# Key norms for the score bound moved into the query phase with a four-slot key ring, and per-tile load semaphores in two layernorm phases

A Trainium2 kernel in raw Bass, reviewed for correctness before it was run.

## The reference

~~~python
import numpy as np
import jax
import jax.numpy as jnp
def _softmax(x, axis=-1):
    return jax.nn.softmax(x, axis=axis)
def _gelu(x):
    return jax.nn.gelu(x, approximate=True)
def _silu(x):
    return jax.nn.silu(x)
def _sigmoid(x):
    return jax.nn.sigmoid(x)
def _layernorm(x, axis=-1, eps=1e-05):
    m = jnp.mean(x, axis=axis, keepdims=True)
    v = jnp.var(x, axis=axis, keepdims=True)
    return (x - m) / jnp.sqrt(v + eps)
def _scatter_add(tgt, idx, src, axis=0):
    return tgt.at[idx].add(src)
def _segment_sum(src, seg, n):
    return jax.ops.segment_sum(src, seg, n)
kernel_name = 'mk_perceiver_d1_seqx_r4_887c45'
def setup_inputs(seed: int=0):
    np.random.seed(seed)
    _w = jnp.asarray
    def _rec_inputs():
        import jax
        import jax.numpy as jnp
        _rk = jax.random.key(seed)
        x = -0.0003929 + 0.9999 * jax.random.normal(jax.random.fold_in(_rk, 1), (16, 64, 1024), jnp.float32)
        _lenS = 64 - jax.random.randint(jax.random.fold_in(_rk, 7), (16,), 0, max(1, 64 // 4) + 1, jnp.int32)
        _lenS2 = 1601 - jax.random.randint(jax.random.fold_in(_rk, 8), (16,), 0, max(1, 1601 // 4) + 1, jnp.int32)
        _ctx_1024P = jax.random.normal(jax.random.fold_in(_rk, 11), (16, 16, 256), jnp.float32)
        _ctx_1024c = jax.random.dirichlet(jax.random.fold_in(_rk, 511), 0.3 * jnp.ones((16,), jnp.float32), (16, 1601))
        _ctx_1024t = jnp.einsum('bsk,bkd->bsd', _ctx_1024c, _ctx_1024P)
        _ctx_1024t = _ctx_1024t * jax.lax.rsqrt(jnp.mean(jnp.square(_ctx_1024t)) + 1e-12) * 0.953939
        ctx_1024 = -1.39393e-06 + 0.999914 * (_ctx_1024t + 0.3 * jax.random.normal(jax.random.fold_in(_rk, 611), (16, 1601, 256), jnp.float32))
        _validS = jnp.arange(64)[None, :] < _lenS[:, None]
        _validS2 = jnp.arange(1601)[None, :] < _lenS2[:, None]
        _causal = jnp.tril(jnp.ones((64, 64), dtype=bool))
        mask_SxS2_ff0 = jnp.where(jnp.ones((64, 1601), dtype=bool), 0.0, -1000000000.0).astype(jnp.float32)
        return (x, ctx_1024, mask_SxS2_ff0)
    x, ctx_1024, mask_SxS2_ff0 = _rec_inputs()
    def _L0_xattn_setup():
        import math
        import jax, jax.numpy as jnp
        import numpy as np
        N_HEADS = 32
        N_KV_HEADS = 8
        N_REP = N_HEADS // N_KV_HEADS
        HEAD_DIM = 1024 // N_HEADS
        key = jax.random.key(seed)
        kq, kk, kv = jax.random.split(key, 3)
        B, S, T = (2, 512, 512)
        q = jax.random.normal(kq, (B, S, N_HEADS * HEAD_DIM), dtype=jnp.float32)
        k = jax.random.normal(kk, (B, T, N_KV_HEADS * HEAD_DIM), dtype=jnp.float32)
        v = jax.random.normal(kv, (B, T, N_KV_HEADS * HEAD_DIM), dtype=jnp.float32)
        mask = jnp.zeros((S, T), dtype=jnp.float32)
        return {'q': q, 'k': k, 'v': v, 'start_pos': 0, 'mask': mask}
    _L0_xattn_all = _L0_xattn_setup()
    _L0_xattn_in = {k: v for k, v in _L0_xattn_all.items() if k in ()}
    del _L0_xattn_all
    def _L0_attn_setup():
        import jax, jax.numpy as jnp
        import numpy as np
        K_FACTOR = 0.5
        key = jax.random.key(seed)
        k1, k2, k3, k4 = jax.random.split(key, 4)
        B, S, H, I = (1, 512, 1024, 2752)
        x = jax.random.normal(k1, (B, S, H), dtype=jnp.float32)
        w_gate = jax.random.normal(k2, (I, H), dtype=jnp.float32) * 0.02
        w_up = jax.random.normal(k3, (I, H), dtype=jnp.float32) * 0.02
        w_down = jax.random.normal(k4, (H, I), dtype=jnp.float32) * 0.02
        return {'x': x, 'w_gate': w_gate, 'w_up': w_up, 'w_down': w_down}
    _L0_attn_all = _L0_attn_setup()
    _L0_attn_in = {k: v for k, v in _L0_attn_all.items() if k in ('w_gate', 'w_up', 'w_down')}
    del _L0_attn_all
    def _L0_ffn_setup():
        import jax, jax.numpy as jnp
        import numpy as np
        B_, S, D = (4, 1024, 1024)
        E, R, O = (8, 16, 1024)
        TOP_K = 2
        SCALING = 8.0 / R
        key = jax.random.key(seed)
        ks = jax.random.split(key, 5)
        x = jax.random.normal(ks[0], (B_, S, D), dtype=jnp.float32)
        router_w = jax.random.normal(ks[1], (E, D), dtype=jnp.float32) * (1.0 / np.sqrt(D))
        router_b = jax.random.normal(ks[2], (E,), dtype=jnp.float32) * 0.01
        A = jax.random.normal(ks[3], (E, R, D), dtype=jnp.float32) * (1.0 / np.sqrt(D))
        Bm = jax.random.normal(ks[4], (E, O, R), dtype=jnp.float32) * 0.02
        return {'x': x, 'router_w': router_w, 'router_b': router_b, 'A': A, 'Bm': Bm}
    _L0_ffn_all = _L0_ffn_setup()
    _L0_ffn_in = {k: v for k, v in _L0_ffn_all.items() if k in ('router_w', 'router_b', 'A', 'Bm')}
    del _L0_ffn_all
    return {'x': x, 'ctx_1024': ctx_1024, 'mask_SxS2_ff0': mask_SxS2_ff0, 'L0_attn_w_gate': _L0_attn_in['w_gate'], 'L0_attn_w_up': _L0_attn_in['w_up'], 'L0_attn_w_down': _L0_attn_in['w_down'], 'L0_ffn_router_w': _L0_ffn_in['router_w'], 'L0_ffn_router_b': _L0_ffn_in['router_b'], 'L0_ffn_A': _L0_ffn_in['A'], 'L0_ffn_Bm': _L0_ffn_in['Bm']}
def reference(x, ctx_1024, mask_SxS2_ff0, L0_attn_w_gate, L0_attn_w_up, L0_attn_w_down, L0_ffn_router_w, L0_ffn_router_b, L0_ffn_A, L0_ffn_Bm):
    import jax
    import jax.numpy as jnp
    def _L0_xattn_ref(q, k, v, start_pos, mask):
        import math
        import jax, jax.numpy as jnp
        import numpy as np
        N_HEADS = 32
        N_KV_HEADS = 8
        N_REP = N_HEADS // N_KV_HEADS
        HEAD_DIM = 1024 // N_HEADS
        b, s, _ = q.shape
        t = k.shape[1]
        xq = q.reshape(b, s, N_KV_HEADS, N_REP, HEAD_DIM)
        xk = k.reshape(b, t, N_KV_HEADS, HEAD_DIM)
        xv = v.reshape(b, t, N_KV_HEADS, HEAD_DIM)
        scores = jnp.einsum('bsgrd,btgd->bgrst', xq, xk) / math.sqrt(HEAD_DIM)
        scores = scores + mask
        probs = jax.nn.softmax(scores.astype(jnp.float32), axis=-1).astype(q.dtype)
        out = jnp.einsum('bgrst,btgd->bsgrd', probs, xv)
        return out.reshape(b, s, N_HEADS * HEAD_DIM)
    def _L0_attn_ref(x, w_gate, w_up, w_down):
        import jax, jax.numpy as jnp
        import numpy as np
        K_FACTOR = 0.5
        s = jax.nn.silu(jnp.einsum('bsh,ih->bsi', x, w_gate))
        B, S, I = s.shape
        k = int(K_FACTOR * I)
        _, idx = jax.lax.top_k(-jnp.abs(s), k)
        flat = s.reshape(B * S, I)
        rows = jnp.arange(B * S)[:, None]
        flat = flat.at[rows, idx.reshape(B * S, k)].set(0.0)
        s = flat.reshape(B, S, I)
        s = s * jnp.einsum('bsh,ih->bsi', x, w_up)
        return jnp.einsum('bsi,hi->bsh', s, w_down)
    def _L0_ffn_ref(x, router_w, router_b, A, Bm):
        import jax, jax.numpy as jnp
        import numpy as np
        B_, S, D = (4, 1024, 1024)
        E, R, O = (8, 16, 1024)
        TOP_K = 2
        SCALING = 8.0 / R
        flat = x.reshape(-1, x.shape[-1])
        N = flat.shape[0]
        logits = flat @ router_w.T + router_b
        probs = jax.nn.softmax(logits, axis=-1)
        topv, topi = jax.lax.top_k(probs, TOP_K)
        gates = topv / jnp.sum(topv, axis=-1, keepdims=True)
        w = jnp.zeros((N, E), dtype=flat.dtype).at[jnp.arange(N)[:, None], topi].add(gates)
        h = jnp.einsum('nd,erd->ner', flat, A)
        hw = h * w[:, :, None]
        out = jnp.einsum('ner,eor->no', hw, Bm) * SCALING
        return out.reshape(*x.shape[:-1], O)
    x = x + _L0_xattn_ref(_layernorm(x, axis=-1), ctx_1024, ctx_1024, 0, mask_SxS2_ff0)
    x = x + _L0_attn_ref(_layernorm(x, axis=-1), L0_attn_w_gate, L0_attn_w_up, L0_attn_w_down)
    x = x + _L0_ffn_ref(_layernorm(x, axis=-1), L0_ffn_router_w, L0_ffn_router_b, L0_ffn_A, L0_ffn_Bm)
    return x
_drawn_inputs = setup_inputs
def setup_inputs(seed=0):
    import zlib
    import numpy as np
    out = dict(_drawn_inputs(seed))
    spreads = {'mask_SxS2_ff0': (0.0, 0.8)}
    factors = {'L0_ffn_router_w': 2.84, 'L0_ffn_router_b': 8.0}
    for name, (base, spread) in spreads.items():
        noise = np.random.default_rng([zlib.crc32(name.encode()), seed]).standard_normal(out[name].shape)
        drawn = base * np.exp(spread * noise) if base else spread * noise
        out[name] = jnp.asarray(drawn.astype(out[name].dtype))
    for name, factor in factors.items():
        out[name] = (out[name] * factor).astype(out[name].dtype)
    return out
~~~

## The kernel before

This version passed the check below.

Parts that the change does not touch are left out, as marked.

~~~python
from contextlib import ExitStack
import numpy as np
import concourse.bass as bass
import concourse.mybir as mybir
F32 = mybir.dt.float32
F32R = mybir.dt.float32r
BF16 = mybir.dt.bfloat16
I32 = mybir.dt.int32
ALU = mybir.AluOpType
ACT = mybir.ActivationFunctionType
AX = mybir.AxisListType
B, S, D = 16, 64, 1024
T, HD = 1601, 32
NH, NG = 32, 8
I = 2752
KEEP_OUT = I // 2
E, R = 8, 16
TOK = B * S
P = 128
TILES = TOK // P
DK = D // P
EPS = 1e-5
BOUND_MOST = 40.0
MASK_MOST = 64.0
FMAX = 3.0e38
TC = (T + P - 1) // P
TLAST = T - (TC - 1) * P
HALF_G = NG // 2
HALF_Q = NH // 2 * S
NJ = 344
NCH = I // NJ
IC = (I + P - 1) // P
ILAST = I - (IC - 1) * P
GROUP = 4
# ... lines 35 to 39 left out
def places(nc, ctx, phase):
# ... lines 41 to 45 left out
    def sb(name, shape, dt):
        return ctx.enter_context(nc.sbuf_tensor(f"{phase}_{name}", shape, dt))
    def ps(name, shape):
        return ctx.enter_context(nc.psum_tensor(f"{phase}_{name}", shape, F32))
    def sem(name):
        sems.append(nc.alloc_semaphore(f"{phase}_{name}"))
        return sems[-1]
    return sb, ps, sem
class LayerNorm:
    def __init__(self, nc, ctx, name):
        sem = places(nc, ctx, name)[2]
        self.stats = ctx.enter_context(nc.sbuf_tensor(name + "_stats", [P, 2, 6], F32))
        self.mv = ctx.enter_context(nc.sbuf_tensor(name + "_mv", [P, 2], F32))
        self.sd = ctx.enter_context(nc.sbuf_tensor(name + "_sd", [P, 1], F32))
        self.rs = ctx.enter_context(nc.sbuf_tensor(name + "_rs", [P, 1], F32))
# ... lines 61 to 63 left out
    STEPS = 4
    def vector(self, dve, x, out, n, gain, out_ready):
# ... lines 66 to 70 left out
        dve.wait_ge(self.steps_done, n * self.STEPS + 2)
        dve.tensor_scalar(self.mv[:, 1:2], self.mv[:, 1:2], EPS, None, ALU.add).then_inc(self.var_ready, 1)
        dve.wait_ge(self.sd_ready, n + 1)
        dve.reciprocal(self.rs[:, :], self.sd[:, :]).then_inc(self.steps_done, 1)
        dve.wait_ge(self.steps_done, n * self.STEPS + 3)
        dve.tensor_scalar(self.rs[:, :], self.rs[:, :], gain, None, ALU.mult).then_inc(self.steps_done, 1)
        dve.wait_ge(self.steps_done, n * self.STEPS + 4)
        dve.tensor_scalar(out, x, self.mv[:, 0:1], self.rs[:, 0:1], ALU.subtract, ALU.mult).then_inc(out_ready, 1)
    def scalar(self, act, n):
        act.wait_ge(self.var_ready, n + 1)
        act.activation(self.sd[:, :], self.mv[:, 1:2], ACT.Sqrt).then_inc(self.sd_ready, 1)
def query_stacks(nc, x, qstack, q_norms):
    with ExitStack() as ctx:
        sb, ps, sem = places(nc, ctx, "queries")
        xt = sb("xt", [P, 2, D], F32)
        q = sb("q", [P, 2, D], F32)
        q3 = sb("q3", [P, NH, 3, HD], F32)
        stack = sb("stack", [3 * HD, 2, 2, NH, S], F32R)
        eye = sb("eye", [P, P], F32)
        bank = [ps(f"qT{i}", [P, 512]) for i in range(2)]
        ln = LayerNorm(nc, ctx, "ln1")
        eye_ready = sem("eye_ready")
        x_full = [sem(f"x_full{j}") for j in range(2)]
        x_used = sem("x_used")
        q_ready = sem("q_ready")
        q3_ready = sem("q3_ready")
        squared = sem("squared")
        normed = sem("normed")
        turned = sem("turned")
        hi_done = sem("hi_done")
        lo_done = sem("lo_done")
        stored = [sem(f"stored{j}") for j in range(2)]
        BLK = NH // 4
        block = ctx.enter_context(nc.Block())
        @block.sync
        def _(sp):
            for it in range(TILES // 2):
                for j in range(2):
                    sp.wait_ge(q_ready, it * 2)
                    sp.dma_start(xt[:, j, :], x[(it * 2 + j) * P:(it * 2 + j + 1) * P, :]).then_inc(x_full[j], 16)
                for j in range(2):
                    sp.wait_ge(lo_done, (it * 2 + j + 1) * BLK)
                    for b in range(2):
                        sp.dma_start(qstack[(it * 2 + j) * 2 + b],
                                     stack[:, j, b].rearrange("p h s -> p (h s)").bitcast(F32)).then_inc(stored[j], 16)
            for j in range(2):
                sp.wait_ge(stored[j], 16 * TILES)
        @block.gpsimd
        def _(pool):
            identity(pool, eye[:, :], eye_ready)
        @block.vector
        def _(dve):
            for it in range(TILES // 2):
                for j in range(2):
                    t = it * 2 + j
                    dve.wait_ge(x_full[j], (it + 1) * 16)
                    dve.wait_ge(turned, t * BLK)
                    if t >= 2:
                        dve.wait_ge(normed, t - 1)
                    ln.vector(dve, xt[:, j, :], q[:, j, :], t, HD ** -0.5, q_ready)
                    dve.wait_ge(q_ready, t + 1)
                    for r in range(3):
                        last = dve.tensor_copy(q3[:, :, r, :], q[:, j, :].rearrange("p (h d) -> p h d", d=HD))
                    last.then_inc(q3_ready, 1)
                    dve.wait_ge(q3_ready, t + 1)
                    dve.tensor_tensor(q[:, j, :], q[:, j, :], q[:, j, :], ALU.mult).then_inc(squared, 1)
                    dve.wait_ge(squared, t + 1)
                    dve.tensor_reduce(q_norms[:, t * NH:(t + 1) * NH], q[:, j, :].rearrange("p (h d) -> p h d", d=HD),
                                      AX.X, ALU.add).then_inc(normed, 1)
                    for n in range(BLK):
                        dve.wait_ge(hi_done, t * BLK + n + 1)
                        lo = stack[2 * HD:, j, :, 4 * n:4 * n + 4, :]
                        src = bank[n % 2][2 * HD:3 * HD, :].rearrange("p (h b s) -> p b h s", b=2, s=S)
                        for b in range(2):
                            last = dve.tensor_tensor(lo[:, b], src[:, b], lo[:, b].bitcast(F32), ALU.subtract)
                        last.then_inc(lo_done, 1)
        @block.scalar
        def _(act):
            for it in range(TILES // 2):
                for j in range(2):
                    t = it * 2 + j
                    ln.scalar(act, t)
                    act.wait_ge(stored[j], it * 32)
                    for n in range(BLK):
                        act.wait_ge(turned, t * BLK + n + 1)
                        src = bank[n % 2][0:3 * HD, :].rearrange("p (h b s) -> p b h s", b=2, s=S)
# ... lines 157 to 175 left out
def attention(nc, x, ctx_nat, ctx_t, mask, qstack, shifts, x1):
    with ExitStack() as ctx:
        sb, ps, sem = places(nc, ctx, "attn")
        SPLIT = 3 * HD
        ROWS = SPLIT + 2
        TE = T + T % 2
# ... lines 182 to 236 left out
        STEPS = 2 * TC
        STACK = 7 * 16
        MAX_AT = {2 * m: m for m in range(8)}
        SHIFT_AT, TURN_AT = 17, 15
# ... lines 241 to 268 left out
        def _(sp):
            for s in start_at_one:
                sp.sem_inc(s)
            for r in range(2):
                sp.dma_start(mask2[r * S:(r + 1) * S, :], mask).then_inc(mask_full, 16)
            for u in range(2):
                load_kraw(sp, 0, u)
# ... lines 276 to 282 left out
            def unit(b, u, last):
# ... lines 284 to 289 left out
                if u == 0:
                    sp.wait_ge(x_added, b + 1)
                    sp.dma_start(xr[:, :], x[bass.ds(b * S, S), :]).then_inc(xr_full, 16)
                if not last:
                    sp.wait_ge(khi_done, n + 3)
# ... lines 295 to 302 left out
                if u == 1:
                    sp.wait_ge(x_added, b + 2)
                    sp.dma_start(x1[bass.ds(b * S, S), :], xo[:, :]).then_inc(x1_stored, 16)
            with sp.Fori(0, B - 1) as b:
                for u in range(2):
# ... lines 308 to 355 left out
        def _(dve):
# ... lines 357 to 371 left out
            def row_max(n, m):
                dve.wait_ge(rows_ready, n * 8 + m + 1)
                if m == 0:
                    dve.wait_ge(neg_ready, n)
                dve.sem_inc(past_wait[0])
                dve.tensor_tensor_reduce(junk[:, :], row_scores[:, 0:T], mask2[:, :], 1.0, -FMAX,
                                         ALU.add, ALU.max, maxima[:, m:m + 1]).then_inc(max_done, 1)
            def negate(n, b, u):
                dve.wait_ge(maxT_ready, n + 1)
                dve.wait_ge(shift_stored, n * 16)
                dve.tensor_scalar(neg[:, 0, :], maxT[0:8, :], -1.0, None, ALU.mult).then_inc(neg_hi, 1)
                dve.wait_ge(neg_hi, n + 1)
                dve.scalar_tensor_tensor(neg[:, 1, :], maxT[0:8, :], -1.0, neg[:, 0, :].bitcast(F32),
                                         ALU.mult, ALU.subtract).then_inc(neg_ready, 1)
            def normalise(n, b, u, p):
                m = n * 2 + p
# ... lines 388 to 400 left out
                if u == 1 and p == 1:
                    dve.wait_ge(o_normed, m + 2)
                    dve.wait_ge(xr_full, (b + 1) * 16)
                    dve.tensor_tensor(xo[:, :], xo[:, :], xr[:, :], ALU.add).then_inc(x_added, 1)
            round_keys(0, 0, 0)
            for p in range(2):
# ... lines 407 to 455 left out
        def _(pe):
# ... lines 457 to 468 left out
            def turn_maxima(n, outputs_turned):
                pe.wait_ge(max_done, n * 8 + 8)
                pe.wait_ge(o_normed, outputs_turned + 1)
                pe.wait_ge(neg_ready, n)
                pe.sem_inc(past_wait[1])
                pe.transpose(maxT, maxima[:, :], eye[:, :]).then_inc(maxT_ready, 1)
            def score(n, b, u, k):
# ... lines 476 to 502 left out
            def turn_output(n, p, maxima_turned):
                pe.wait_ge(o_copied, n * 2 + p + 2)
                pe.wait_ge(neg_ready, maxima_turned)
                pe.wait_ge(o_normed, n * 2 + p + 1)
                pe.sem_inc(past_wait[1])
                for j in range(2):
                    for h in range(2):
# ... lines 510 to 528 left out
                        turn_output(n, 0, n + 1)
                    if more and k == SHIFT_AT:
                        turn_maxima(n + 1, n * 2 + 1)
                turn_output(n, 1, n + 2 if more else n + 1)
            with pe.Fori(0, B - 1) as b:
                for u in range(2):
                    unit(b, u, False)
            for u in range(2):
                unit(B - 1, u, True)
def score_bound(nc, x_bound, ctx_nat, mask, bound, bounded):
    with ExitStack() as ctx:
        sb, ps, sem = places(nc, ctx, "bound")
        kn = sb("kn", [P, 2, TC, NG, HD], F32)
        k2 = sb("k2", [P, B, TC, NG], F32)
        mk = sb("mk", [P, T], F32)
        most = sb("most", [P, 3], F32)
        all_most = sb("all_most", [P, 3], F32)
        low = sb("low", [P, 1], F32)
        prod = sb("prod", [P, 1], F32)
        ok = sb("ok", [P, 2], F32)
        k_full = [sem(f"k_full{j}") for j in range(2)]
        mk_full = sem("mk_full")
        squared = sem("squared")
        summed = sem("summed")
        step = sem("step")
        reduced = sem("reduced")
        prod_ready = sem("prod_ready")
        bound_ready = sem("bound_ready")
        block = ctx.enter_context(nc.Block())
        @block.sync
        def _(sp):
            sp.dma_start(mk[0:S, :], mask).then_inc(mk_full, 16)
            sp.sem_inc(summed, 2)
            with sp.Fori(0, B // 2) as it:
                for j in range(2):
                    b = it * 2 + j
                    sp.wait_ge(summed, b + 1)
                    v = ctx_nat[bass.ds(b, 1)]
                    kj = kn[:, j].rearrange("p c g d -> p c (g d)")
                    sp.dma_start(kj[:, 0:TC - 1, :], v[:, 0:(TC - 1) * P].rearrange("o (c p) d -> p (o c) d", p=P)
                                 ).then_inc(k_full[j], 16)
                    sp.dma_start(kj[0:TLAST, TC - 1, :], v[:, (TC - 1) * P:T].rearrange("o p d -> (o p) d")
                                 ).then_inc(k_full[j], 16)
        @block.scalar
        def _(act):
            for b in range(B):
                j = b % 2
                act.wait_ge(k_full[j], (b // 2 + 1) * 32)
                act.activation(kn[:, j, 0:TC - 1], kn[:, j, 0:TC - 1], ACT.Square)
                act.activation(kn[0:TLAST, j, TC - 1], kn[0:TLAST, j, TC - 1], ACT.Square).then_inc(squared, 1)
            act.wait_ge(prod_ready, 1)
            act.activation(bound, prod[:, :], ACT.Sqrt).then_inc(bound_ready, 1)
        @block.vector
        def _(dve):
            dve.memset(k2[:, :, :, :], 0.0).then_inc(step, 1)
            dve.memset(most[:, :], 0.0).then_inc(step, 1)
            dve.wait_ge(step, 2)
            for b in range(B):
                j = b % 2
                dve.wait_ge(squared, b + 1)
                dve.tensor_reduce(k2[:, b, 0:TC - 1, :], kn[:, j, 0:TC - 1], AX.X, ALU.add)
                dve.tensor_reduce(k2[0:TLAST, b, TC - 1, :], kn[0:TLAST, j, TC - 1], AX.X, ALU.add
                                  ).then_inc(summed, 1)
            dve.wait_ge(summed, B + 2)
            dve.wait_ge(mk_full, 16)
            dve.tensor_reduce(most[:, 1:2], k2[:, :, :, :].rearrange("p b c g -> p (b c g)"), AX.X,
                              ALU.max).then_inc(step, 1)
            dve.tensor_reduce(most[:, 0:1], x_bound, AX.X, ALU.max).then_inc(step, 1)
            dve.tensor_reduce(low[0:S, :], mk[0:S, :], AX.X, ALU.max).then_inc(step, 1)
            dve.wait_ge(step, 5)
            dve.scalar_tensor_tensor(most[0:S, 2:3], low[0:S, :], -1.0, low[0:S, :], ALU.mult,
                                     ALU.max).then_inc(step, 1)
            dve.wait_ge(reduced, 1)
            dve.tensor_tensor(prod[:, :], all_most[:, 0:1], all_most[:, 1:2], ALU.mult).then_inc(step, 1)
            dve.tensor_scalar(ok[:, 0:1], all_most[:, 2:3], MASK_MOST, None, ALU.is_le).then_inc(step, 1)
            dve.wait_ge(step, 8)
            dve.scalar_tensor_tensor(bounded, prod[:, :], BOUND_MOST ** 2, ok[:, 0:1], ALU.is_le,
                                     ALU.mult).then_inc(step, 1)
            dve.tensor_scalar(prod[:, :], prod[:, :], 1.001, None, ALU.mult).then_inc(prod_ready, 1)
            dve.wait_ge(bound_ready, 1)
        @block.gpsimd
        def _(pool):
            pool.wait_ge(step, 6)
            pool.partition_all_reduce(all_most[:, :], most[:, :], P, bass.bass_isa.ReduceOp.max).then_inc(reduced, 1)
def attention_bounded(nc, x, ctx_nat, ctx_t, mask, bound, qstack, x1):
    with ExitStack() as ctx:
        sb, ps, sem = places(nc, ctx, "fast")
        SPLIT = 3 * HD
        SLOTS = 4
        AHEAD = 3
        kraw = sb("kraw", [P, 2, T], F32)
        khi = sb("khi", [P, T], F32R)
# ... lines 621 to 662 left out
        F_SLOT, F_ACC, F_ONE = SLOTS, 2, 1
        starts = ((mask_added, F_SLOT), (exp_done, F_SLOT), (pv_done, F_SLOT), (o_copied, F_ACC),
                  (o_turned, F_ONE), (o_normed, F_ONE), (x_added, F_ONE), (x1_stored, F_ONE))
        STEPS = 2 * TC
        STACK = 7 * 16
        COPY_AT, TURN_AT, NORM_AT = 1, 3, 6
# ... lines 669 to 704 left out
        def _(sp):
            for s, value in starts:
                sp.sem_inc(s, value)
            sp.dma_start(mask_s[:, :], mask).then_inc(mask_full, 16)
            for u in range(2):
                load_kraw(sp, 0, u)
# ... lines 711 to 716 left out
            def store(b):
                sp.wait_ge(x_added, b + 1 + F_ONE)
                sp.dma_start(x1[bass.ds(b * S, S), :], xo[:, :]).then_inc(x1_stored, 16)
            def unit(b, u, first, last):
                n = b * 2 + u
# ... lines 722 to 726 left out
                if u == 0:
                    if not first:
                        store(b - 1)
                    sp.dma_start(xr[:, :], x[bass.ds(b * S, S), :]).then_inc(xr_full, 16)
                if not last:
                    sp.wait_ge(khi_done, n + 3)
# ... lines 733 to 740 left out
        def _(pool):
# ... lines 742 to 748 left out
            def augment(n, b, u):
                pool.wait_ge(vraw_full[u], (b + 1) * 32)
                pool.sem_inc(past_wait[2])
                vr = vraw[:, u].rearrange("p c (g d) -> p c g d", d=HD)
                for c in range(TC - 1):
                    pool.tensor_copy(vaug[:, u, c, :, 0:HD], vr[:, c])
                pool.tensor_copy(vaug[0:TLAST, u, TC - 1, :, 0:HD], vr[0:TLAST, TC - 1]).then_inc(vaug_done, 1)
            split_low(0, 0)
            augment(0, 0, 0)
# ... lines 758 to 772 left out
        def _(dve):
            dve.wait_ge(mask_full, 16)
            dve.tensor_reduce(row_most[:, :], mask_s[:, :], AX.X, ALU.max).then_inc(mask_step, 1)
            dve.wait_ge(mask_step, 1)
            dve.tensor_scalar(mask_s[:, :], mask_s[:, :], row_most[:, 0:1], bound[0:S, :], ALU.subtract,
# ... lines 778 to 792 left out
            def add_mask(n, u, k):
# ... lines 794 to 797 left out
                dve.tensor_tensor(masked[0:rows(c), j, :].rearrange("p (h s) -> p h s", s=S),
                                  scores[0:rows(c), j, :].rearrange("p (h s) -> p h s", s=S), m,
                                  ALU.add).then_inc(mask_added, 1)
            def normalise(b, u, p):
                m = (b * 2 + u) * 2 + p
# ... lines 803 to 815 left out
                if u == 1 and p == 1:
                    dve.wait_ge(o_normed, m + 1 + F_ONE)
                    dve.wait_ge(xr_full, (b + 1) * 16)
                    dve.tensor_tensor(xo[:, :], xo[:, :], xr[:, :], ALU.add).then_inc(x_added, 1)
            def unit(b, u, first, last):
                n = b * 2 + u
# ... lines 822 to 830 left out
            KEYS_AT = 13
# ... lines 832 to 854 left out
        def _(pe):
# ... lines 856 to 888 left out
            def turn_output(b, u, p):
                m = (b * 2 + u) * 2 + p
                pe.wait_ge(o_copied, m + 1 + F_ACC)
                pe.wait_ge(o_normed, m + F_ONE)
                pe.sem_inc(past_wait[1])
                for h in range(2):
                    for q in range(2):
# ... lines 896 to 913 left out
def transposed_split(nc, x1, z_hi, z_lo):
    with ExitStack() as ctx:
        sb, ps, sem = places(nc, ctx, "z")
        xt = sb("xt2", [P, TILES, D], F32)
        z = sb("z", [P, 2, D], F32)
        eye = sb("eye", [P, P], F32)
        bank = [ps(f"zT{i}", [P, 4, P]) for i in range(2)]
        ln = LayerNorm(nc, ctx, "ln2")
        eye_ready = sem("eye_ready")
        x_full = sem("x2_full")
        z_ready = sem("z_ready")
        turned = sem("z_turned")
        hi_done = sem("z_hi_done")
        lo_done = sem("z_lo_done")
        block = ctx.enter_context(nc.Block())
        @block.sync
        def _(sp):
            for t in range(TILES):
                sp.dma_start(xt[:, t, :], x1[t * P:(t + 1) * P, :]).then_inc(x_full, 16)
                sp.wait_ge(x_full, 16 * (t + 1))
        @block.gpsimd
        def _(pool):
            identity(pool, eye[:, :], eye_ready)
        @block.vector
        def _(dve):
            for t in range(TILES):
                dve.wait_ge(x_full, 16 * (t + 1))
                if t >= 2:
                    dve.wait_ge(turned, 2 * (t - 1))
                ln.vector(dve, xt[:, t, :], z[:, t % 2, :], t, 1.0, z_ready)
                for h in range(2):
                    dve.wait_ge(hi_done, 2 * t + h + 1)
                    ks, ts = slice(4 * h, 4 * h + 4), slice(t * P, (t + 1) * P)
                    dve.tensor_tensor(z_lo[:, ks, ts], bank[h][:, :, :], z_hi[:, ks, ts].bitcast(F32),
                                      ALU.subtract).then_inc(lo_done, 1)
        @block.scalar
# ... lines 950 to 967 left out
class Search:
    ROUNDS = 32
    STEPS = 7
# ... lines 971 to 991 left out
    MINE = GROUP // 2
# ... lines 993 to 1001 left out
    def scalar_round(self, act, n):
        act.wait_ge(self.cand_ready, n + 1)
        for t in range(self.MINE, GROUP):
            last = act.activation(self.below[:, t, :], self.mag[:, t, :], ACT.Sign,
                                  bias=self.cand[:, t:t + 1].bitcast(F32), scale=-1.0,
                                  accum_out=self.count[:, t:t + 1])
        last.then_inc(self.summed, 1)
    def vector(self, dve):
        top = float(1 << 30)
# ... lines 1011 to 1017 left out
        with dve.Fori(0, self.ROUNDS) as n:
# ... lines 1019 to 1024 left out
            dve.wait_ge(self.counted, n + 1)
            dve.wait_ge(self.summed, n + 1)
            dve.tensor_tensor(self.fewer[:, :], self.count[:, :], self.limit[:, :],
                              ALU.is_lt).then_inc(self.step_done, 1)
            dve.wait_ge(self.step_done, base + 1)
            dve.tensor_tensor(self.taken[:, :], self.fewer[:, :], self.bitf[:, :],
                              ALU.mult).then_inc(self.step_done, 1)
            dve.wait_ge(self.step_done, base + 2)
            dve.tensor_scalar(self.bitf[:, :], self.bitf[:, :], 0.5, None, ALU.mult).then_inc(self.step_done, 1)
            dve.tensor_tensor(self.thr, self.thr, self.taken[:, :], ALU.bitwise_or).then_inc(self.step_done, 1)
            dve.wait_ge(self.step_done, base + 3)
# ... lines 1036 to 1040 left out
    def settle(self, dve):
# ... lines 1042 to 1048 left out
        dve.tensor_scalar(self.need[:, a], self.count[:, a], -1.0, float(KEEP_OUT), ALU.mult,
                          ALU.add).then_inc(self.settled, 1)
        dve.wait_ge(self.settled, 2)
        dve.tensor_scalar(self.short[:, m], self.upto[:, m], KEEP_OUT - 0.5, None, ALU.is_lt).then_inc(self.settled, 1)
        dve.tensor_tensor(self.count[:, m], self.count[:, m], self.upto[:, m], ALU.subtract).then_inc(self.settled, 1)
        dve.wait_ge(self.settled, 4)
        dve.tensor_scalar(self.count[:, m], self.count[:, m], float(I), None, ALU.add).then_inc(self.settled, 1)
        dve.tensor_copy(self.taken[:, m], self.short[:, m]).then_inc(self.settled, 1)
        dve.wait_ge(self.settled, 6)
        dve.tensor_tensor(self.thr[:, m], self.thr[:, m], self.taken[:, m], ALU.add).then_inc(self.settled, 1)
        dve.tensor_tensor(self.upto[:, m], self.upto[:, m], self.count[:, m], ALU.subtract).then_inc(self.settled, 1)
        dve.wait_ge(self.settled, 8)
        dve.tensor_tensor(self.upto[:, m], self.upto[:, m], self.short[:, m], ALU.mult).then_inc(self.settled, 1)
        dve.wait_ge(self.settled, 9)
        dve.tensor_tensor(self.count[:, m], self.count[:, m], self.upto[:, m], ALU.add).then_inc(self.settled, 1)
        dve.wait_ge(self.settled, 10)
        dve.tensor_scalar(self.need[:, m], self.count[:, m], -1.0, float(KEEP_OUT), ALU.mult,
                          ALU.add).then_inc(self.settled, 1)
def project(nc, name, w, z_hi, z_lo, out, search=None):
    with ExitStack() as ctx:
        sb, ps, sem = places(nc, ctx, name)
        BANKS = TILES
# ... lines 1071 to 1086 left out
        def _(sp):
            def load(n):
                sp.wait_ge(lo_done, n)
                sp.dma_start(raw[:, :, :].rearrange("p k c -> p (k c)"),
                             w[bass.ds(n, 1)].rearrange("o p c -> (o p) c")).then_inc(raw_full, 16)
            def store(n):
                sp.wait_ge(copied, (n + 2) * TILES + 1)
# ... lines 1094 to 1106 left out
        def _(pool):
            def split(n, j, first):
                pool.wait_ge(raw_full, (n + 1) * 16)
                if not first:
                    pool.wait_ge(product_done, (n - 1) * TILES + 1)
                pool.sem_inc(past_wait)
                pool.tensor_copy(hi[:, j], raw[:, :, :]).then_inc(hi_done, 1)
                pool.wait_ge(hi_done, n + 1)
# ... lines 1115 to 1153 left out
def kept_rows(nc, group, s_in, u_in, thr, need, h_hi, h_lo):
    with ExitStack() as ctx:
# ... lines 1156 to 1174 left out
        QUADS = (IC + 3) // 4
# ... lines 1176 to 1198 left out
        def _(dve):
# ... lines 1200 to 1209 left out
            for t in range(GROUP):
# ... lines 1211 to 1216 left out
                dve.tensor_tensor_scan(rank[:, :], equal[:, :], equal[:, :], 0.0, ALU.add,
                                       ALU.max).then_inc(step_done, 1)
                dve.wait_ge(step_done, 3 * t + 2)
                dve.scalar_tensor_tensor(equal[:, :], rank[:, :], need[:, t:t + 1], equal[:, :],
                                         ALU.is_gt, ALU.mult).then_inc(step_done, 1)
                dve.wait_ge(step_done, 3 * t + 3)
                dve.scalar_tensor_tensor(equal[:, :], mag[:, :], v, equal[:, :],
                                         ALU.is_gt, ALU.add).then_inc(keep_done, 1)
                dve.wait_ge(keep_done, t + 1)
                dve.wait_ge(product_ready, t + 1)
                dve.tensor_tensor(ux[:, t % 2], ux[:, t % 2], equal[:, :], ALU.mult).then_inc(h_ready, 1)
                if t >= 1:
                    lows(t - 1)
# ... lines 1230 to 1260 left out
def down(nc, group, w_down, h_hi, h_lo, x1, x2, search=None):
    with ExitStack() as ctx:
        sb, ps, sem = places(nc, ctx, f"down{group}")
        RAWS = 3
# ... lines 1265 to 1280 left out
        def _(sp):
# ... lines 1282 to 1292 left out
            for t in range(GROUP):
                sp.wait_ge(added, t + 1)
                sp.dma_start(x2[r + t * P:r + (t + 1) * P, :], xin[:, t, :]).then_inc(stored, 16)
            sp.wait_ge(stored, 16 * GROUP)
        def round_high(copy, eng, k):
# ... lines 1298 to 1321 left out
        def _(dve):
# ... lines 1323 to 1329 left out
            for t in range(GROUP):
                dve.tensor_tensor(xin[:, t, :], acc[:, t, :], xin[:, t, :], ALU.add).then_inc(added, 1)
        @block.tensor
        def _(pe):
# ... lines 1334 to 1343 left out
def mixture(nc, x2, router_wt, router_b, a_t, b_t, out):
    with ExitStack() as ctx:
        sb, ps, sem = places(nc, ctx, "mix")
        ER = E * R
# ... lines 1348 to 1367 left out
        zbank = [ps(f"z3T{i}", [P, 4, P]) for i in range(2)]
        hbank = ps("hbank", [P, 512])
        tbank = ps("tbank", [P, 512])
        obank = ps("obank", [P, 2, D])
        ln = LayerNorm(nc, ctx, "ln3")
        eye_ready = sem("eye_ready")
        early_ready = sem("early_ready")
        w_full = sem("w3_full")
        bias_full = sem("bias_full")
        x_full = sem("x3_full")
        z_ready = sem("z3_ready")
        turned = sem("z3_turned")
        zt_ready = sem("zt3_ready")
        h_ready = sem("h3_ready")
        h_copied = sem("h3_copied")
        step = sem("gate_step")
        gate_ready = sem("gate_ready")
        exp_ready = sem("exp_ready")
        hw_ready = sem("hw_ready")
        hw_turned = sem("hw_turned")
        hwt_ready = sem("hwt_ready")
        out_ready = sem("out_ready")
        added = sem("out_added")
        stored = sem("out_stored")
        wide = lambda a: a.unsqueeze(2).broadcast_to([P, TILES, E])
        block = ctx.enter_context(nc.Block())
        @block.sync
        def _(sp):
            sp.dma_start(bias[:, :], router_b.broadcast_to([P, E])).then_inc(bias_full, 16)
            for t in range(TILES):
                sp.dma_start(xt[:, t, :], x2[t * P:(t + 1) * P, :]).then_inc(x_full, 16)
                sp.wait_ge(x_full, 16 * (t + 1))
            for t in range(TILES):
                sp.wait_ge(added, t + 1)
                sp.dma_start(out[t * P:(t + 1) * P, :], xt[:, t, :]).then_inc(stored, 16)
            sp.wait_ge(stored, 16 * TILES)
        @block.gpsimd
        def _(pool):
            identity(pool, eye[:, :], eye_ready)
            for e in range(E):
                last = pool.memset(early[:, :, e], float(E - e))
# ... lines 1409 to 1423 left out
            for t in range(TILES):
                act.wait_ge(hw_turned, t + 1)
                if t >= 2:
                    act.wait_ge(out_ready, t - 1)
                act.copy(hwt[:, t % 2, :], tbank[:, (t % 2) * P:(t % 2 + 1) * P]).then_inc(hwt_ready, 1)
        @block.vector
        def _(dve):
            dve.wait_ge(bias_full, 16)
            for t in range(TILES):
                dve.wait_ge(x_full, 16 * (t + 1))
                if t >= 2:
                    dve.wait_ge(turned, 2 * (t - 1))
                ln.vector(dve, xt[:, t, :], z[:, t % 2, :], t, 1.0, z_ready)
                dve.wait_ge(h_ready, t + 1)
                dve.tensor_tensor(left[:, 0, t, :], hbank[:, (t % 2) * 256:(t % 2) * 256 + E], bias[:, :], ALU.add)
                dve.tensor_copy(h[:, t, :], hbank[:, (t % 2) * 256 + E:(t % 2) * 256 + E + ER]).then_inc(h_copied, 1)
            dve.wait_ge(h_copied, TILES)
            dve.wait_ge(early_ready, 1)
            for r in range(2):
                dve.tensor_reduce(top[:, r, :], left[:, r], AX.X, ALU.max).then_inc(step, 1)
                dve.wait_ge(step, 6 * r + 1)
                dve.tensor_tensor(is_top[:, :, :], left[:, r], wide(top[:, r, :]), ALU.is_equal).then_inc(step, 1)
                dve.wait_ge(step, 6 * r + 2)
                dve.tensor_tensor(is_top[:, :, :], is_top[:, :, :], early[:, :, :], ALU.mult).then_inc(step, 1)
                dve.wait_ge(step, 6 * r + 3)
                dve.tensor_reduce(key[:, :], is_top[:, :, :], AX.X, ALU.max).then_inc(step, 1)
                dve.wait_ge(step, 6 * r + 4)
                dve.tensor_tensor(first[:, r], is_top[:, :, :], wide(key[:, :]), ALU.is_equal).then_inc(step, 1)
                dve.wait_ge(step, 6 * r + 5)
                if r == 0:
                    dve.scalar_tensor_tensor(left[:, 1], first[:, 0], -FMAX, left[:, 0],
                                             ALU.mult, ALU.add).then_inc(step, 1)
                    dve.wait_ge(step, 6)
            dve.tensor_tensor(diff[:, :], top[:, 1, :], top[:, 0, :], ALU.subtract).then_inc(gate_ready, 1)
            dve.wait_ge(exp_ready, 1)
            dve.tensor_scalar(total[:, :], gate[:, 1, :], 1.0, None, ALU.add).then_inc(step, 1)
            dve.wait_ge(step, 12)
            dve.reciprocal(gate[:, 0, :], total[:, :]).then_inc(step, 1)
            dve.wait_ge(step, 13)
            dve.tensor_tensor(gate[:, 1, :], gate[:, 1, :], gate[:, 0, :], ALU.mult).then_inc(step, 1)
            dve.wait_ge(step, 14)
            for r in range(2):
                dve.tensor_tensor(first[:, r], first[:, r], wide(gate[:, r, :]), ALU.mult).then_inc(step, 1)
            dve.wait_ge(step, 16)
            dve.tensor_tensor(wts[:, :, :], first[:, 0], first[:, 1], ALU.add).then_inc(step, 1)
            dve.wait_ge(step, 17)
            def weight(t):
                if t >= 2:
                    dve.wait_ge(hw_turned, t - 1)
                dve.scalar_tensor_tensor(hw[:, t % 2, :].rearrange("p (e r) -> p e r", r=R),
                                         h[:, t, :].rearrange("p (e r) -> p e r", r=R), 8.0 / R,
                                         wts[:, t, :].unsqueeze(2).broadcast_to([P, E, R]),
                                         ALU.mult, ALU.mult).then_inc(hw_ready, 1)
            weight(0)
            for t in range(TILES):
                if t + 1 < TILES:
                    weight(t + 1)
                dve.wait_ge(out_ready, t + 1)
                dve.tensor_tensor(xt[:, t, :], obank[:, t % 2, :], xt[:, t, :], ALU.add).then_inc(added, 1)
        @block.tensor
        def _(pe):
# ... lines 1485 to 1514 left out
def program(nc, x, ctx_nat, ctx_t, mask, w_gate, w_up, w_down, router_wt, router_b, a_t, b_t, out):
    qstack = nc.dram_tensor("qstack", [B, 3 * HD, NH * S], F32, kind="Internal").ap()
    shifts = nc.dram_tensor("shifts", [2, 2, HALF_Q], F32, kind="Internal").ap()
    x1 = nc.dram_tensor("x1", [TOK, D], F32, kind="Internal").ap()
    x2 = nc.dram_tensor("x2", [TOK, D], F32, kind="Internal").ap()
    s = nc.dram_tensor("s", [TOK, I], F32, kind="Internal").ap()
    u = nc.dram_tensor("u", [TOK, I], F32, kind="Internal").ap()
    with ExitStack() as ctx:
        sb = places(nc, ctx, "scores")[0]
        q_norms = sb("q_norms", [P, TILES * NH], F32)
        bound = sb("bound", [P, 1], F32)
        bounded = sb("bounded", [P, 1], I32)
        query_stacks(nc, x, qstack, q_norms)
        score_bound(nc, q_norms[:, :], ctx_nat, mask, bound[:, :], bounded[:, :])
        small = nc.values_load(bounded[0:1, 0:1], min_val=0, max_val=1)
        with nc.If(small > 0):
            attention_bounded(nc, x, ctx_nat, ctx_t, mask, bound, qstack, x1)
        with nc.Else():
            attention(nc, x, ctx_nat, ctx_t, mask, qstack, shifts, x1)
    with nc.sbuf_tensor("thr", [P, GROUP], I32) as thr, nc.sbuf_tensor("need", [P, GROUP], F32) as need:
        search = (s, thr[:, :], need[:, :])
        with nc.sbuf_tensor("z_hi", [P, DK, TOK], F32R) as z_hi, \
                nc.sbuf_tensor("z_lo", [P, DK, TOK], F32R) as z_lo:
# ... lines 1538 to 1540 left out
        with nc.sbuf_tensor("h_hi", [P, IC, GROUP * P], F32R) as h_hi, \
                nc.sbuf_tensor("h_lo", [P, IC, GROUP * P], F32R) as h_lo:
# ... lines 1543 to 1547 left out
def kernel(x, ctx_1024, mask_SxS2_ff0, L0_attn_w_gate, L0_attn_w_up, L0_attn_w_down,
# ... lines 1549 to 1571 left out
    ins = [nc.dram_tensor(name, a.shape, F32, kind="ExternalInput").ap() for name, a in arrays.items()]
    out = nc.dram_tensor("out", [TOK, D], F32, kind="ExternalOutput").ap()
# ... lines 1574 to 1577 left out
~~~

## The change

The score bound needs the squared norm of every key head. This version computes those norms during `query_stacks`, where GpSimd is otherwise idle: SP streams the context through four SBUF slots, GpSimd squares in place, and VectorE sums into `k_norms` between its own query steps. `score_bound` is then left with only the maxima and the final test. In `transposed_split` and `mixture`, each token tile gets its own load semaphore so that all eight loads can be in flight together.

~~~diff
--- before.py
+++ after.py
@@ -78,9 +78,9 @@
         dve.tensor_scalar(out, x, self.mv[:, 0:1], self.rs[:, 0:1], ALU.subtract, ALU.mult).then_inc(out_ready, 1)
     def scalar(self, act, n):
         act.wait_ge(self.var_ready, n + 1)
         act.activation(self.sd[:, :], self.mv[:, 1:2], ACT.Sqrt).then_inc(self.sd_ready, 1)
-def query_stacks(nc, x, qstack, q_norms):
+def query_stacks(nc, x, ctx_nat, qstack, q_norms, k_norms):
     with ExitStack() as ctx:
         sb, ps, sem = places(nc, ctx, "queries")
         xt = sb("xt", [P, 2, D], F32)
         q = sb("q", [P, 2, D], F32)
@@ -88,9 +88,15 @@
         stack = sb("stack", [3 * HD, 2, 2, NH, S], F32R)
         eye = sb("eye", [P, P], F32)
         bank = [ps(f"qT{i}", [P, 512]) for i in range(2)]
         ln = LayerNorm(nc, ctx, "ln1")
+        KSLOTS = 4
+        kn = sb("kn", [P, KSLOTS, TC, NG, HD], F32)
         eye_ready = sem("eye_ready")
+        k_full = [sem(f"k_full{j}") for j in range(KSLOTS)]
+        k_squared = sem("k_squared")
+        k_summed = sem("k_summed")
+        k_cleared = sem("k_cleared")
         x_full = [sem(f"x_full{j}") for j in range(2)]
         x_used = sem("x_used")
         q_ready = sem("q_ready")
         q3_ready = sem("q3_ready")
@@ -103,13 +109,29 @@
         BLK = NH // 4
         block = ctx.enter_context(nc.Block())
         @block.sync
         def _(sp):
+            def load_keys(b):
+                if b >= KSLOTS:
+                    sp.wait_ge(k_summed, b - KSLOTS + 1)
+                v = ctx_nat[b:b + 1]
+                kj = kn[:, b % KSLOTS].rearrange("p c g d -> p c (g d)")
+                sp.dma_start(kj[:, 0:TC - 1, :], v[:, 0:(TC - 1) * P].rearrange("o (c p) d -> p (o c) d", p=P)
+                             ).then_inc(k_full[b % KSLOTS], 16)
+                sp.dma_start(kj[0:TLAST, TC - 1, :], v[:, (TC - 1) * P:T].rearrange("o p d -> (o p) d")
+                             ).then_inc(k_full[b % KSLOTS], 16)
             for it in range(TILES // 2):
                 for j in range(2):
                     sp.wait_ge(q_ready, it * 2)
                     sp.dma_start(xt[:, j, :], x[(it * 2 + j) * P:(it * 2 + j + 1) * P, :]).then_inc(x_full[j], 16)
+                if it == 0:
+                    load_keys(0)
+                    load_keys(1)
                 for j in range(2):
+                    t = it * 2 + j
+                    if t < TILES - 1:
+                        load_keys(2 * t + 2)
+                        load_keys(2 * t + 3)
                     sp.wait_ge(lo_done, (it * 2 + j + 1) * BLK)
                     for b in range(2):
                         sp.dma_start(qstack[(it * 2 + j) * 2 + b],
                                      stack[:, j, b].rearrange("p h s -> p (h s)").bitcast(F32)).then_inc(stored[j], 16)
@@ -117,10 +139,23 @@
                 sp.wait_ge(stored[j], 16 * TILES)
         @block.gpsimd
         def _(pool):
             identity(pool, eye[:, :], eye_ready)
+            for b in range(B):
+                pool.wait_ge(k_full[b % KSLOTS], (b // KSLOTS + 1) * 32)
+                full = kn[:, b % KSLOTS, 0:TC - 1]
+                short = kn[0:TLAST, b % KSLOTS, TC - 1]
+                pool.tensor_tensor(full, full, full, ALU.mult)
+                pool.tensor_tensor(short, short, short, ALU.mult).then_inc(k_squared, 1)
         @block.vector
         def _(dve):
+            dve.memset(k_norms[:, :, :, :], 0.0).then_inc(k_cleared, 1)
+            dve.wait_ge(k_cleared, 1)
+            def sum_keys(b):
+                dve.wait_ge(k_squared, b + 1)
+                dve.tensor_reduce(k_norms[:, b, 0:TC - 1, :], kn[:, b % KSLOTS, 0:TC - 1], AX.X, ALU.add)
+                dve.tensor_reduce(k_norms[0:TLAST, b, TC - 1, :], kn[0:TLAST, b % KSLOTS, TC - 1], AX.X, ALU.add
+                                  ).then_inc(k_summed, 1)
             for it in range(TILES // 2):
                 for j in range(2):
                     t = it * 2 + j
                     dve.wait_ge(x_full[j], (it + 1) * 16)
@@ -136,15 +171,21 @@
                     dve.tensor_tensor(q[:, j, :], q[:, j, :], q[:, j, :], ALU.mult).then_inc(squared, 1)
                     dve.wait_ge(squared, t + 1)
                     dve.tensor_reduce(q_norms[:, t * NH:(t + 1) * NH], q[:, j, :].rearrange("p (h d) -> p h d", d=HD),
                                       AX.X, ALU.add).then_inc(normed, 1)
+                    if t >= 1:
+                        sum_keys(2 * t - 2)
                     for n in range(BLK):
                         dve.wait_ge(hi_done, t * BLK + n + 1)
                         lo = stack[2 * HD:, j, :, 4 * n:4 * n + 4, :]
                         src = bank[n % 2][2 * HD:3 * HD, :].rearrange("p (h b s) -> p b h s", b=2, s=S)
                         for b in range(2):
                             last = dve.tensor_tensor(lo[:, b], src[:, b], lo[:, b].bitcast(F32), ALU.subtract)
                         last.then_inc(lo_done, 1)
+                    if t >= 1:
+                        sum_keys(2 * t - 1)
+            sum_keys(B - 2)
+            sum_keys(B - 1)
         @block.scalar
         def _(act):
             for it in range(TILES // 2):
                 for j in range(2):
@@ -534,82 +575,53 @@
                 for u in range(2):
                     unit(b, u, False)
             for u in range(2):
                 unit(B - 1, u, True)
-def score_bound(nc, x_bound, ctx_nat, mask, bound, bounded):
+def score_bound(nc, q_norms, k_norms, mask, bound, bounded):
     with ExitStack() as ctx:
         sb, ps, sem = places(nc, ctx, "bound")
-        kn = sb("kn", [P, 2, TC, NG, HD], F32)
-        k2 = sb("k2", [P, B, TC, NG], F32)
         mk = sb("mk", [P, T], F32)
         most = sb("most", [P, 3], F32)
         all_most = sb("all_most", [P, 3], F32)
         low = sb("low", [P, 1], F32)
         prod = sb("prod", [P, 1], F32)
         ok = sb("ok", [P, 2], F32)
-        k_full = [sem(f"k_full{j}") for j in range(2)]
         mk_full = sem("mk_full")
-        squared = sem("squared")
-        summed = sem("summed")
         step = sem("step")
         reduced = sem("reduced")
         prod_ready = sem("prod_ready")
         bound_ready = sem("bound_ready")
         block = ctx.enter_context(nc.Block())
         @block.sync
         def _(sp):
             sp.dma_start(mk[0:S, :], mask).then_inc(mk_full, 16)
-            sp.sem_inc(summed, 2)
-            with sp.Fori(0, B // 2) as it:
-                for j in range(2):
-                    b = it * 2 + j
-                    sp.wait_ge(summed, b + 1)
-                    v = ctx_nat[bass.ds(b, 1)]
-                    kj = kn[:, j].rearrange("p c g d -> p c (g d)")
-                    sp.dma_start(kj[:, 0:TC - 1, :], v[:, 0:(TC - 1) * P].rearrange("o (c p) d -> p (o c) d", p=P)
-                                 ).then_inc(k_full[j], 16)
-                    sp.dma_start(kj[0:TLAST, TC - 1, :], v[:, (TC - 1) * P:T].rearrange("o p d -> (o p) d")
-                                 ).then_inc(k_full[j], 16)
         @block.scalar
         def _(act):
-            for b in range(B):
-                j = b % 2
-                act.wait_ge(k_full[j], (b // 2 + 1) * 32)
-                act.activation(kn[:, j, 0:TC - 1], kn[:, j, 0:TC - 1], ACT.Square)
-                act.activation(kn[0:TLAST, j, TC - 1], kn[0:TLAST, j, TC - 1], ACT.Square).then_inc(squared, 1)
             act.wait_ge(prod_ready, 1)
             act.activation(bound, prod[:, :], ACT.Sqrt).then_inc(bound_ready, 1)
         @block.vector
         def _(dve):
-            dve.memset(k2[:, :, :, :], 0.0).then_inc(step, 1)
             dve.memset(most[:, :], 0.0).then_inc(step, 1)
-            dve.wait_ge(step, 2)
-            for b in range(B):
-                j = b % 2
-                dve.wait_ge(squared, b + 1)
-                dve.tensor_reduce(k2[:, b, 0:TC - 1, :], kn[:, j, 0:TC - 1], AX.X, ALU.add)
-                dve.tensor_reduce(k2[0:TLAST, b, TC - 1, :], kn[0:TLAST, j, TC - 1], AX.X, ALU.add
-                                  ).then_inc(summed, 1)
-            dve.wait_ge(summed, B + 2)
+            dve.wait_ge(step, 1)
             dve.wait_ge(mk_full, 16)
-            dve.tensor_reduce(most[:, 1:2], k2[:, :, :, :].rearrange("p b c g -> p (b c g)"), AX.X,
+            dve.tensor_reduce(most[:, 1:2], k_norms[:, :, :, :].rearrange("p b c g -> p (b c g)"), AX.X,
                               ALU.max).then_inc(step, 1)
-            dve.tensor_reduce(most[:, 0:1], x_bound, AX.X, ALU.max).then_inc(step, 1)
+            dve.tensor_reduce(most[:, 0:1], q_norms, AX.X, ALU.max).then_inc(step, 1)
             dve.tensor_reduce(low[0:S, :], mk[0:S, :], AX.X, ALU.max).then_inc(step, 1)
-            dve.wait_ge(step, 5)
+            dve.wait_ge(step, 4)
             dve.scalar_tensor_tensor(most[0:S, 2:3], low[0:S, :], -1.0, low[0:S, :], ALU.mult,
                                      ALU.max).then_inc(step, 1)
             dve.wait_ge(reduced, 1)
             dve.tensor_tensor(prod[:, :], all_most[:, 0:1], all_most[:, 1:2], ALU.mult).then_inc(step, 1)
             dve.tensor_scalar(ok[:, 0:1], all_most[:, 2:3], MASK_MOST, None, ALU.is_le).then_inc(step, 1)
-            dve.wait_ge(step, 8)
+            dve.wait_ge(step, 7)
             dve.scalar_tensor_tensor(bounded, prod[:, :], BOUND_MOST ** 2, ok[:, 0:1], ALU.is_le,
                                      ALU.mult).then_inc(step, 1)
             dve.tensor_scalar(prod[:, :], prod[:, :], 1.001, None, ALU.mult).then_inc(prod_ready, 1)
             dve.wait_ge(bound_ready, 1)
         @block.gpsimd
         def _(pool):
-            pool.wait_ge(step, 6)
+            pool.wait_ge(step, 5)
             pool.partition_all_reduce(all_most[:, :], most[:, :], P, bass.bass_isa.ReduceOp.max).then_inc(reduced, 1)
 def attention_bounded(nc, x, ctx_nat, ctx_t, mask, bound, qstack, x1):
     with ExitStack() as ctx:
         sb, ps, sem = places(nc, ctx, "fast")
@@ -919,26 +931,25 @@
         eye = sb("eye", [P, P], F32)
         bank = [ps(f"zT{i}", [P, 4, P]) for i in range(2)]
         ln = LayerNorm(nc, ctx, "ln2")
         eye_ready = sem("eye_ready")
-        x_full = sem("x2_full")
+        x_full = [sem(f"x2_full{t}") for t in range(TILES)]
         z_ready = sem("z_ready")
         turned = sem("z_turned")
         hi_done = sem("z_hi_done")
         lo_done = sem("z_lo_done")
         block = ctx.enter_context(nc.Block())
         @block.sync
         def _(sp):
             for t in range(TILES):
-                sp.dma_start(xt[:, t, :], x1[t * P:(t + 1) * P, :]).then_inc(x_full, 16)
-                sp.wait_ge(x_full, 16 * (t + 1))
+                sp.dma_start(xt[:, t, :], x1[t * P:(t + 1) * P, :]).then_inc(x_full[t], 16)
         @block.gpsimd
         def _(pool):
             identity(pool, eye[:, :], eye_ready)
         @block.vector
         def _(dve):
             for t in range(TILES):
-                dve.wait_ge(x_full, 16 * (t + 1))
+                dve.wait_ge(x_full[t], 16)
                 if t >= 2:
                     dve.wait_ge(turned, 2 * (t - 1))
                 ln.vector(dve, xt[:, t, :], z[:, t % 2, :], t, 1.0, z_ready)
                 for h in range(2):
@@ -1373,9 +1384,9 @@
         eye_ready = sem("eye_ready")
         early_ready = sem("early_ready")
         w_full = sem("w3_full")
         bias_full = sem("bias_full")
-        x_full = sem("x3_full")
+        x_full = [sem(f"x3_full{t}") for t in range(TILES)]
         z_ready = sem("z3_ready")
         turned = sem("z3_turned")
         zt_ready = sem("zt3_ready")
         h_ready = sem("h3_ready")
@@ -1394,10 +1405,9 @@
         @block.sync
         def _(sp):
             sp.dma_start(bias[:, :], router_b.broadcast_to([P, E])).then_inc(bias_full, 16)
             for t in range(TILES):
-                sp.dma_start(xt[:, t, :], x2[t * P:(t + 1) * P, :]).then_inc(x_full, 16)
-                sp.wait_ge(x_full, 16 * (t + 1))
+                sp.dma_start(xt[:, t, :], x2[t * P:(t + 1) * P, :]).then_inc(x_full[t], 16)
             for t in range(TILES):
                 sp.wait_ge(added, t + 1)
                 sp.dma_start(out[t * P:(t + 1) * P, :], xt[:, t, :]).then_inc(stored, 16)
             sp.wait_ge(stored, 16 * TILES)
@@ -1429,9 +1439,9 @@
         @block.vector
         def _(dve):
             dve.wait_ge(bias_full, 16)
             for t in range(TILES):
-                dve.wait_ge(x_full, 16 * (t + 1))
+                dve.wait_ge(x_full[t], 16)
                 if t >= 2:
                     dve.wait_ge(turned, 2 * (t - 1))
                 ln.vector(dve, xt[:, t, :], z[:, t % 2, :], t, 1.0, z_ready)
                 dve.wait_ge(h_ready, t + 1)
@@ -1523,10 +1533,11 @@
         sb = places(nc, ctx, "scores")[0]
         q_norms = sb("q_norms", [P, TILES * NH], F32)
         bound = sb("bound", [P, 1], F32)
         bounded = sb("bounded", [P, 1], I32)
-        query_stacks(nc, x, qstack, q_norms)
-        score_bound(nc, q_norms[:, :], ctx_nat, mask, bound[:, :], bounded[:, :])
+        with nc.sbuf_tensor("k_norms", [P, B, TC, NG], F32) as k_norms:
+            query_stacks(nc, x, ctx_nat, qstack, q_norms, k_norms)
+            score_bound(nc, q_norms[:, :], k_norms, mask, bound[:, :], bounded[:, :])
         small = nc.values_load(bounded[0:1, 0:1], min_val=0, max_val=1)
         with nc.If(small > 0):
             attention_bounded(nc, x, ctx_nat, ctx_t, mask, bound, qstack, x1)
         with nc.Else():
~~~

## The check

The check is the build for the chip, then a run in the instruction-level simulator with its race detector on. The run must end, and the outputs must be finite and agree with the reference within bounds. The ways it can end:

A. it passes
B. a data race: two accesses to the same memory (SBUF, PSUM or DRAM) that nothing orders, a PSUM bank conflict among them
C. a semaphore race: a wait that different increments can meet, or an increment or clear that is not ordered with a wait and can change what the wait sees
D. deadlock or hang: instructions wait on each other for ever, whether the build finds the cycle, the simulator stops, or the run times out
E. NaN or inf turns up in an output or on the way
F. wrong values: finite, but they differ from the reference by more than the check allows
G. a read of memory that was never written or still holds another tile's data, or an access out of bounds
H. the build refuses the kernel: no space, an operand or instruction that the hardware rules do not allow, or a check of the builder such as low-precision accumulation
I. the chip stops the program with an error

## The review, before the run

**Key ring deadlock (highest risk).** SP now blocks on VectorE inside the loop that also feeds VectorE.
- `load_keys(b)` waits `k_summed >= b - 3` for b >= 4. At step t it loads 2t+2 and 2t+3, so it waits for 2t-1 and 2t.
- VectorE reaches 2t-1 in the middle of step t (`sum_keys(2 * t - 2)`) and 2t at its end (`sum_keys(2 * t - 1)`).
- Step t=1: key 4 needs count 1 and key 5 needs count 2. Both come from VectorE step 1, whose `xt` was loaded at it=0.
- Step t=2: VectorE needs `x_full[0] >= 32`. SP issues that load after key 5 and `lo_done >= 16`, both produced within VectorE step 1.
- ScalarE at t=2 waits `stored[0] >= 32`. Those two stores were issued at t=0, when `load_keys(2)` and `load_keys(3)` had no wait.
- Step t=6: keys 14 and 15 need 11 and 12, from `sum_keys(10)` and `sum_keys(11)` in that same step.

No cycle exists. Loads cover 0 to 15. Sums cover 0 to 13 in the loop and 14 and 15 after it.

**Slot reuse.** DMA writes a slot, GpSimd squares it after `k_full[b % KSLOTS] >= (b // KSLOTS + 1) * 32`, VectorE reads after `k_squared >= b + 1`, and SP refills after `k_summed`. Two DMAs share a slot's semaphore, but the wait is for their full total of 32. The next pair cannot start before that slot is summed, so no partial count can satisfy a wait.

**Increment only on the second instruction.** GpSimd's `full` multiply carries no increment; `short` does. Each core takes its share in order, and an instruction completes only when all eight cores are done, so `short` covers `full`. The passing `augment` has the same shape. The two multiplies touch different chunks, so neither reads the other's output across cores. VectorE's pair of reduces is unchanged in form from the old `score_bound`.

**Uninitialised bytes.** TC is 13 and TLAST is 65. Rows 65 to 127 of chunk 12 are never loaded, but `short` and the second reduce both stop at TLAST. The matching `k_norms` entries are zeroed by the memset, and `dve.wait_ge(k_cleared, 1)` orders it before the sums.

**End of the query phase (least trust).** Counts 15 and 16 of `k_summed` are waited on by nobody, and `score_bound` reads `k_norms` next. The end of the Block orders this. The visible code of `transposed_split` appears to rely on the same thing: its last `z_lo` writes have no shown final wait. `settle` also ends on an increment, and a later phase reads `need`. Part of that code is not shown.

**`score_bound` renumbering.** The memset gives step 1 and three reduces give 4. The mask maximum gives 5, where GpSimd waits. `prod` and `ok` give 7, where VectorE waits. All agree. The mask DMA is still covered by `mk_full`.

**Per-tile semaphores.** Each `xt[:, t, :]` is its own region, written once by DMA. VectorE waits `x_full[t] >= 16` for all eight tiles, so no load outlives the block. In `mixture` the store waits on `added`, which follows that VectorE wait.

**Space.** Bytes per partition: `kn` 53,248; `stack` 32,768; `q3` 12,288; `xt` and `q` 8,192 each; `k_norms` 6,656. With the small tiles this is about 122 KB. The Trainium skill's SBUF page gives about 208 KiB usable.

**Operands.** The GpSimd operands are fp32 in SBUF, starting at partition 0, with up to three free dimensions that are contiguous. The static slice `ctx_nat[b:b + 1]` keeps the leading dimension, so the rearranges match the old ones.

**Numerics.** fp32 squares replace the ScalarE Square. The bound keeps its 1.001 margin.

Chances: A 91%, B 3%, C 1%, D 1%, E 0.5%, F 1%, G 0.5%, H 1.5%, I 0.5%.

Forecast: A.

## The result

The version passed the check.

## Which parts matter

Each of these was run through the same check:

- the change without its part at lines 147 to 578 (from `@block.scalar`) of the kernel before: was refused by the build ("NotImplementedError: Indexing sbuf tensor with a RuntimeValue at partition dimension is not supported /   line 1602, in kernel: program(nc, *ins, out) /   line 1556, in program: score_bound(nc, q_norms[:, :], k_norms, mask, bound[:, :], bounded[:, :])")

## Why

**The key ring cannot lock up.** SP waits inside `load_keys` for sums that VectorE makes, and VectorE waits for `xt` tiles that SP loads.
- In `load_keys`, `sp.wait_ge(k_summed, b - KSLOTS + 1)` asks for a count of `b - 3`. At step t the two loads ask for 2t-1 and 2t.
- VectorE reaches those counts in the same step, through `sum_keys(2 * t - 2)` and `sum_keys(2 * t - 1)`.
- Inside a pair of tiles, both `xt` loads stand before the key loads in SP's code. At t=1, keys 4 and 5 need counts 1 and 2, both made in VectorE's step 1.
- ScalarE's `act.wait_ge(stored[j], it * 32)` needs stores that SP issued two steps earlier.
- VectorE's step t sums keys 2t-2 and 2t-1, which SP issued at its step t-2, or before step 0 when t is 1.

Fewer slots would have broken this (worked out from the code, not run). With three, `load_keys(5)` at t=1 would wait for count 3, made by `sum_keys(2)` in VectorE's step 2. That step first needs `x_full[0]` at 32, from a load that SP issues only at it=1, after `load_keys(5)` in its code. SP and VectorE would then wait for each other for ever. Four is the least that works with this placement.

**A slot has one owner at a time.** The DMAs write it, and GpSimd starts after `(b // KSLOTS + 1) * 32`, the full total of both DMAs. VectorE follows `dve.wait_ge(k_squared, b + 1)`, and SP refills after `k_summed`. A GpSimd wait for only 16 of each 32 could pass on a mixture of the two transfers' increments (not run).

**Every key is loaded and summed once.** Loads cover 0 and 1, then 2t+2 and 2t+3 for t from 0 to 6, which is 0 to 15. Sums cover 0 to 13 for t from 1 to 7, and 14 and 15 after the loop.

**No unwritten bytes are read.** TLAST is 65, and `short` and the second reduce both stop there. The `k_norms` rows 65 to 127 in the last chunk are zeros from the memset, which `dve.wait_ge(k_cleared, 1)` orders before the sums.

**The step counts in `score_bound` agree.** The memset and three reduces give 4, the mask maximum 5, and `prod` and `ok` 7. The waits are 1, 4, 5 and 7.

**The per-tile semaphores are needed once the loads overlap and each tile is waited for alone.** SP's wait after each load is gone, so eight loads may be in flight. On one shared semaphore, `16 * (t + 1)` could be met partly by a later tile's completions. Now `dve.wait_ge(x_full[t], 16)` counts one transfer only. VectorE waits on all eight, so no load outlives its phase.

**What the partial run shows.** Without lines 147 to 578 of the change, `score_bound` keeps its old signature and loads. `k_norms` then arrives under the name `ctx_nat`, and `ctx_nat[bass.ds(b, 1)]` indexes an SBUF tensor's partitions with a runtime value, which the build refuses. This shows only that the caller and `score_bound` must change together. It does not test the ring, the pair of multiplies or the per-tile semaphores.

**Not settled.** Nothing printed shows which branch of `nc.If(small > 0)` ran. `bound` appears to enter the bounded path as a shift before the exponential, so the output comparison may be a weak test of each entry of `k_norms`; part of that code is left out. The end of the Block orders the hand-over of the last sums; SP's last wait is for 12, so counts 13 to 16 of `k_summed` have no waiter in the printed code. The same holds there for the last `normed` counts behind `q_norms`, and the version before passed with that.

## On a chip

GpSimd's `full` multiply has no increment of its own, and `short` covers only 65 partitions, so cores 5 to 7 have no share of it. The Trainium skill's GPSIMD page says that completion waits for all eight cores but that consecutive Pool instructions are no barrier between them; whether the completion of `short` proves on silicon that those cores' writes of `full` have landed is not shown. `augment`, in the version before, relies on the same form.

## The review in hindsight

The forecast was right. The deciding step was the table of SP's waits against VectorE's sums, "it waits for 2t-1 and 2t", followed by placing the `xt` loads and ScalarE's `stored` wait at steps 1 and 2. That closed the cycle through SP's new wait. The other new one, `sum_keys` waiting for a key that SP has yet to load, the review did not write out; it is closed because those keys are issued at SP's step t-2 or before step 0.

Two points were thinner than they read. "so `short` covers `full`" took in-order work per core as enough, without noting that cores 5 to 7 have no partitions in `short`. The simulator accepted it, but the step is an inference.

For the end of the query phase, the review leaned on `transposed_split` and `settle`. A closer precedent stood in the same function: `q_norms` is written under `normed`, whose last counts nothing in the printed code waits on, and `score_bound` already read it in the version that passed. That would have justified more trust in the place called least trusted.

The review also did not say how little room the ring has: three slots would lock up. It named counts 15 and 16 of `k_summed` as waited on by nobody, but 13 and 14 have no waiter in the printed code either.

## What to carry to other kernels

When a prefetch with a blocking wait is placed in a queue that also feeds the consumer, list for each step the count the wait needs and the step that makes it, and check that everything this step needs is issued earlier in the queue. Find the smallest number of slots that still works, because the count can be part of the correctness. When waits between DMAs are removed so that they overlap, give each transfer in flight its own semaphore, or wait only for the full total of all that share one, and check that no further transfer starts on it before a wait for that total has passed, the issuer's own or one that the issuer is ordered after. When data moves from one phase to another, change the callee's signature and body together with the call.
